# A change to a kernel

A Trainium2 kernel in raw Bass. Each change is traced through the code before it is run; then its result is given, and at the end why.

## The inputs

From the reference program:

~~~python
kernel_name = 'mk_hybrid_d1_jaxref_r8_9dc3aa'
~~~

The reference program's inputs, by name, type and shape:

~~~text
L0_attn_a_x: float32 [4, 512, 128]
L0_attn_a_W_q: float32 [64, 128]
L0_attn_a_W_k: float32 [64, 128]
L0_attn_a_W_v: float32 [1024, 128]
L0_attn_a_W_nudge: float32 [16, 4, 4]
L0_attn_a_chamber_bonus: float32 [16, 16]
L0_attn_a_W_out: float32 [128, 1024]
L0_attn_a_simple_roots: float32 [4, 4]
L0_attn_b_Wq: float32 [128, 128]
L0_attn_b_Wk: float32 [128, 128]
L0_attn_b_Wv: float32 [128, 128]
L0_attn_b_Wo: float32 [128, 128]
L0_attn_b_gn_w: float32 [128]
L0_attn_b_gn_b: float32 [128]
L0_ffn_router_DE: float32 [128, 8]
L0_ffn_w_in_shared_FD: float32 [256, 128]
L0_ffn_w_out_shared_DF: float32 [128, 256]
L0_ffn_w_swiglu_FD: float32 [256, 128]
L0_ffn_w_in_eDF: float32 [8, 128, 256]
L0_ffn_w_swiglu_eDF: float32 [8, 128, 256]
L0_ffn_w_out_eFD: float32 [8, 256, 128]
~~~

## The kernel

This version passes the check below. Parts that the changes do not touch are left out, as marked.

~~~python
import numpy as np
import concourse.bass as bass
from concourse import mybir
from contextlib import ExitStack
def hybrid_block_kernel(nc: bass.Bass, x_in: bass.AP, w_qk: bass.AP, w_qk_rows: bass.AP, fold: bass.AP,
                        w_v: bass.AP, bonus: bass.AP, w_out: bass.AP, ret_qkv: bass.AP, ret_o: bass.AP,
                        gn: bass.AP, router: bass.AP, ffn_in: bass.AP, ffn_out: bass.AP,
                        consts: bass.AP, out: bass.AP, stages: str = "frf"):
    F32 = mybir.dt.float32
    BF16 = mybir.dt.bfloat16
    I32 = mybir.dt.int32
    ALU = mybir.AluOpType
    ACT = mybir.ActivationFunctionType
    AX = mybir.AxisListType
    P = 128
    B, T, D = x_in.shape
    TT = T // P
    NT = B * TT
    H = 16
    HG = 4
    NG = H // HG
    STEPS = B * NG
    J = TT * H
    DK = 4
    DV = w_v.shape[1] // H
    VW = DV + 1
    SLOT = 32
    E = router.shape[1]
    U = E + 1
    FF = ffn_in.shape[1] // (2 * U)
    RD = D // H
    EPS = 1e-5
    NORM2 = 1e-24
    LOW = -3.0e38
    PB = 4
    SPAN = 10 * P
    ctx = ExitStack()
    with ctx:
        def sb(name, shape, dt=F32):
            return ctx.enter_context(nc.sbuf_tensor(name, shape, dt))
        def sem(name):
            return ctx.enter_context(nc.semaphore(name))
        x = sb("x", [P, NT, D])
        cst = sb("cst", [P, consts.shape[1]])
        ident = cst[:, 0:128]
        causal = cst[:, 128:256]
# ... lines 47 to 50 left out
        before = cst[:, 768:832]
        decay128 = cst[:, 832:833]
        identb = sb("identb", [P, P], BF16)
        wff = sb("wff", [P, U, 2 * FF])
        wfo = sb("wfo", [P, U, 2, D])
        wr = sb("wr", [P, E])
        rqkv = sb("rqkv", [P, 3 * D])
        rwo = sb("rwo", [P, D])
        gnw = sb("gnw", [P, 2])
        wproj = sb("wproj", [P, 4 * H * DK])
        wrows = sb("wrows", [H * DK, 2 * D])
        wfold = sb("wfold", [H * DK, 2 * H * DK])
        wv = sb("wv", [P, H * DV])
        wo = sb("wo", [P, 2 * NG, D])
        st6 = sb("st6", [P, TT, 6])
# ... lines 66 to 69 left out
        xn = sb("xn", [P, TT, D])
        xnT = sb("xnT", [P, T])
        big = sb("big", [P, STEPS * TT * HG * VW])
        V = big[:, :].rearrange("p (b g t r w) -> p b g t r w", b=B, g=NG, t=TT, r=HG)
# ... lines 74 to 107 left out
        btab = sb("btab", [P, H, 16])
# ... lines 109 to 112 left out
        bank = [ctx.enter_context(nc.psum_tensor(f"bank{i}", [P, 512], F32)) for i in range(8)]
        names = """loads loads_late consts_ready fold_ready proj_ready xn_ready xn_turned xnT_ready qk_done
# ... lines 115 to 119 left out
            sc_ready m_static m_turned m_copied"""
        S = {n: sem(n) for n in names.split()}
        block = ctx.enter_context(nc.Block())
        def barrier(eng, n):
            eng.drain().then_inc(S["phase"], 1)
            eng.wait_ge(S["phase"], 4 * n)
        FINAL = 4 * (2 + 2 * stages.count('f') + stages.count('r'))
        QB, KB, AVB, SB = bank[6], bank[7], bank[4:6], bank[0:4]
        BLK = [0, 512, 1024, 896]
        CHUNKS = [((0, 0),), ((1, 0), (3, 384)), ((2, 0),)]
        WIDTH = [512, 512, 256]
        ve = nc.vector
# ... lines 132 to 157 left out
        @block.sync
        def _(sp):
            early = ((x[:], x_in.rearrange("b (t p) d -> p (b t) d", p=P)), (cst[:], consts),
                     (wproj[:, 0:2 * H * DK], w_qk), (wrows[:], w_qk_rows), (wfold[:], fold),
                     (btab[:], bonus.partition_broadcast(P)), (wv[:], w_v))
            for dst, src in early:
                sp.dma_start(dst, src).then_inc(S["loads"], 16)
            late = ((wo[:], w_out), (wr[:], router), (wff[:], ffn_in), (wfo[:], ffn_out),
                    (rqkv[:], ret_qkv), (rwo[:], ret_o), (gnw[:], gn))
            for dst, src in late:
                sp.dma_start(dst, src).then_inc(S["loads_late"], 16)
            sp.wait_ge(S["phase"], FINAL)
            sp.dma_start(out.rearrange("b (t p) d -> p (b t) d", p=P), x[:]).then_inc(S["stored"], 16)
            sp.wait_ge(S["stored"], 16)
        def proj_pe(pe):
            te = nc.tensor
            pe.wait_ge(S["loads"], 7 * 16)
            pe.wait_ge(S["consts_ready"], 1)
            te.matmul(bank[0][:, 0:64], wrows[:, 0:D], wfold[:, 0:64], start=True, stop=True)
# ... lines 177 to 272 left out
        def proj_dve(dve):
            dve.wait_ge(S["loads"], 7 * 16)
            ve.tensor_copy(identb[:, :], ident).then_inc(S["consts_ready"], 1)
            for s in (qs, ks):
# ... lines 277 to 357 left out
        def average(pe, te, s, g, tiles=range(TT)):
# ... lines 359 to 425 left out
            def step(s, first=False, final=False):
                exps(s, 1, not first)
                exps(s, 2, not first)
                exps(s, 3, not first)
                if not final:
                    exps(s + 1, 0)
# ... lines 432 to 466 left out
            def add(s):
                dve.wait_ge(S["outed"], s + 1)
                xs_ = x[:, bass.ds((s // NG) * TT, TT), :]
                ve.tensor_tensor(xs_, xs_, KB[:, :].rearrange("p (t d) -> p t d", t=TT), ALU.add)\
                    .then_inc(S["added"], 1)
                ve.drain()
# ... lines 473 to 475 left out
            def outputs(s):
                for c in range(2):
                    dve.wait_ge(S["o_turned"], 2 * s + c + 1)
                    ve.tensor_copy(ot[:, c, :], (QB, KB)[c][:, :]).then_inc(S["o_copied"], 1)
# ... lines 480 to 499 left out
        late = [0]
        def room2(n):
            late[0] += n
            assert late[0] <= STEPS * TT * HG * VW
            return big[:, late[0] - n:late[0]]
        xall = room2(NT * D).rearrange("p (t d) -> p t d", t=NT)
        ghalf = room2(NT * U).rearrange("p (t u) -> p t u", t=NT)
        gsq = room2(NT * U).rearrange("p (t u) -> p t u", t=NT)
        sc = room2(TT * E).rearrange("p (t e) -> p t e", t=TT)
        pair1 = room2(TT * E * E).rearrange("p (t e j) -> p t e j", t=TT, e=E)
        pair2 = room2(TT * E * E).rearrange("p (t e j) -> p t e j", t=TT, e=E)
        rank = room2(TT * E).rearrange("p (t e) -> p t e", t=TT)
        gate = room2(TT * E).rearrange("p (t e) -> p t e", t=TT)
        xstat = room2(D)
        xT = room2(P)
        hT = room2(3 * 2 * P).rearrange("p (n c) -> p n c", n=3)
        hid = room2(3 * 2 * P).rearrange("p (n c) -> p n c", n=3)
        tan = room2(3 * 2 * P).rearrange("p (n c) -> p n c", n=3)
        MID, HTB, OUTB, XTB = bank[0:3], bank[3:6], bank[6], bank[7]
        NU = U * NT
        def route_dve(dve, f):
            with dve.Fori(0, B) as b:
                dve.wait_ge(S["x_turned"], f * B + b + 1)
                layernorm(b, lambda t: xn[:, t, :]).then_inc(S["x_static"], 1)
                ve.drain()
                ve.tensor_copy(xall[:, bass.ds(b * TT, TT), :], xn[:, :, :])
                dve.wait_ge(S["f_scored"], f * B + b + 1)
                ve.tensor_copy(sc[:, :, :], bank[2][:, 0:TT * E].rearrange("p (t e) -> p t e", t=TT))\
                    .then_inc(S["sc_ready"], 1)
                ve.drain()
                for t in range(TT):
                    mine = sc[:, t, :].rearrange("p (e j) -> p e j", j=1).to_broadcast([P, E, E])
                    theirs = sc[:, t:t + 1, :].to_broadcast([P, E, E])
                    ve.tensor_tensor(pair1[:, t], theirs, mine, ALU.is_gt)
                    ve.tensor_tensor(pair2[:, t], theirs, mine, ALU.is_ge)
                ve.drain()
                for t in range(TT):
                    ve.tensor_tensor(pair2[:, t], pair2[:, t], before.rearrange("p (e j) -> p e j", e=E), ALU.mult)
                ve.drain()
                ve.tensor_tensor(pair1[:, :, :, :], pair1[:, :, :, :], pair2[:, :, :, :], ALU.max)
                ve.drain()
                ve.tensor_reduce(rank[:, :, :], pair1[:, :, :, :], AX.X, ALU.add)
                ve.drain()
                ve.tensor_scalar(rank[:, :, :], rank[:, :, :], 2.0, None, ALU.is_lt)
                dve.wait_ge(S["tanh_ready"], B + f * B + b + 1)
                ve.tensor_scalar(gate[:, :, :], gate[:, :, :], 0.25, 0.25, ALU.mult, ALU.add)
                ve.drain()
                gh = ghalf[:, bass.ds(b * TT, TT), 0:E]
                ve.tensor_tensor(rank[:, :, :], gate[:, :, :], rank[:, :, :], ALU.mult)
                ve.drain()
                ve.tensor_copy(gh, rank[:, :, :])
                ve.scalar_tensor_tensor(gsq[:, bass.ds(b * TT, TT), 0:E], rank[:, :, :], 2.0, rank[:, :, :],
                                        ALU.mult, ALU.mult).then_inc(S["f_gated"], 1)
                ve.drain()
        def route_pe(pe, f):
            te = nc.tensor
            if f == 0:
                pe.sem_inc(S["x_turned"], 1)
            with pe.Fori(0, B) as b:
                pe.wait_ge(S["x_static"], f * B + b + 1)
                for t in range(TT):
                    last = te.transpose(bank[0][:, t * P:(t + 1) * P], xn[:, t, :], ident)
                last.then_inc(S["x_turned"], 1)
                pe.wait_ge(S["x_copied"], f * B + b + 1)
                pe.wait_ge(S["f_gated"], f * B + b + 1)
                for t in range(TT):
                    last = te.matmul(bank[2][:, t * E:(t + 1) * E], xnT[:, t * P:(t + 1) * P], wr[:, :],
                                     start=True, stop=True)
                last.then_inc(S["f_scored"], 1)
        def route_act(act, f):
            se = nc.scalar
            with act.Fori(0, B) as b:
                act.wait_ge(S["x_turned"], f * B + b + 2)
                se.activation(xnT[:, :], bank[0][:, :], ACT.Copy).then_inc(S["x_copied"], 1)
                act.wait_ge(S["sc_ready"], f * B + b + 1)
                se.activation(gate[:, :, :], sc[:, :, :], ACT.Tanh, scale=0.5).then_inc(S["tanh_ready"], 1)
        def moe_pe(pe, f):
            te = nc.tensor
            base = f * NU
            def turn_x(t):
                pe.wait_ge(S["m_static"], f * NT + t + 1)
                te.transpose(XTB[:, 0:P], xstat, ident).then_inc(S["m_turned"], 1)
            def mid(t, u):
                if u == 0:
                    pe.wait_ge(S["m_copied"], f * NT + t + 1)
                pe.wait_ge(S["hidden"], base + U * t + u + 1)
                te.matmul(MID[u % 3][:, :], xT, wff[:, u, :], start=True, stop=True).then_inc(S["mids"], 1)
            def turn_h(t, u):
                pe.wait_ge(S["hidden"], base + U * t + u + 4)
                pe.wait_ge(S["h_copied"], base + U * t + u + 1)
                for c in range(2):
                    last = te.transpose(HTB[u % 3][:, c * P:(c + 1) * P], hid[:, u % 3, c * P:(c + 1) * P], ident)
                last.then_inc(S["h_turned"], 1)
            def down(t, u):
                pe.wait_ge(S["h_copied"], base + U * t + u + 4)
                if u == 0:
                    pe.wait_ge(S["f_added"], f * NT + t + 1)
                for c in range(2):
                    last = te.matmul(OUTB[:, 0:D], hT[:, u % 3, c * P:(c + 1) * P], wfo[:, u, c, :],
                                     start=(u == 0 and c == 0), stop=(u == U - 1 and c == 1))
                if u == U - 1:
                    last.then_inc(S["f_out"], 1)
            def tile(t, first=False, final=False):
                for u in range(U):
                    mid(t, u)
                    for k, fn in ((2, turn_h), (3, down)):
                        if u >= k:
                            fn(t, u - k)
                        elif not first:
                            fn(t - 1, U + u - k)
                    if u == 5 and not final:
                        turn_x(t + 1)
            turn_x(0)
            tile(0, first=True)
            with pe.Fori(1, NT - 1) as t:
                tile(t)
            tile(NT - 1, final=True)
            turn_h(NT - 1, U - 2)
            down(NT - 1, U - 3)
            turn_h(NT - 1, U - 1)
            down(NT - 1, U - 2)
            down(NT - 1, U - 1)
        def moe_act(act, f):
            se = nc.scalar
            base = f * NU
            if f == 0:
                act.sem_inc(S["h_copied"], 3)
            def tanh(t, u):
                act.wait_ge(S["mids"], base + U * t + u + 1)
                se.activation(tan[:, u % 3, :], MID[u % 3][:, 0:FF], ACT.Tanh, scale=ghalf[:, t, u:u + 1])\
                    .then_inc(S["tanhs"], 1)
            def copy_h(t, u):
                act.wait_ge(S["h_turned"], base + U * t + u + 1)
                se.activation(hT[:, u % 3, :], HTB[u % 3][:, 0:2 * P], ACT.Copy).then_inc(S["h_copied"], 1)
            def copy_x(t):
                act.wait_ge(S["m_turned"], f * NT + t + 1)
                se.activation(xT, XTB[:, 0:P], ACT.Copy).then_inc(S["m_copied"], 1)
            def tile(t, first=False, final=False):
                for u in range(U):
                    tanh(t, u)
                    if u == U - 1 and not final:
                        copy_x(t + 1)
                    if u >= 2:
                        copy_h(t, u - 2)
                    elif not first:
                        copy_h(t - 1, U + u - 2)
            copy_x(0)
            tile(0, first=True)
            with act.Fori(1, NT - 1) as t:
                tile(t)
            tile(NT - 1, final=True)
            copy_h(NT - 1, U - 2)
            copy_h(NT - 1, U - 1)
        def moe_dve(dve, f):
            base = f * NU
            if f == 0:
                dve.sem_inc(S["hidden"], 3)
                dve.sem_inc(S["f_added"], 1)
            def hide(t, u):
                dve.wait_ge(S["tanhs"], base + U * t + u + 1)
                m = MID[u % 3]
                ve.scalar_tensor_tensor(tan[:, u % 3, :], tan[:, u % 3, :], 1.0, m[:, 0:FF], ALU.add, ALU.mult)
                ve.drain()
                ve.scalar_tensor_tensor(hid[:, u % 3, :], tan[:, u % 3, :], gsq[:, t, u:u + 1], m[:, FF:2 * FF],
                                        ALU.mult, ALU.mult).then_inc(S["hidden"], 1)
            def add(t):
                dve.wait_ge(S["f_out"], f * NT + t + 1)
                ve.tensor_tensor(x[:, t, :], x[:, t, :], OUTB[:, 0:D], ALU.add).then_inc(S["f_added"], 1)
            def tile(t, first=False):
                for u in range(U):
                    hide(t, u)
                    if u == 1 and not first:
                        add(t - 1)
            tile(0, first=True)
            with dve.Fori(1, NT) as t:
                tile(t)
            add(NT - 1)
        def moe_pool(pool, f):
            ge = nc.gpsimd
            ge.tensor_copy(xstat, xall[:, 0, :]).then_inc(S["m_static"], 1)
            with pool.Fori(1, NT) as t:
                pool.wait_ge(S["m_turned"], f * NT + t)
                ge.tensor_copy(xstat, xall[:, t, :]).then_inc(S["m_static"], 1)
        late[0] = 0
# ... lines 684 to 803 left out
        def retain_act(act):
            se = nc.scalar
            with act.Fori(0, B) as b:
# ... lines 807 to 816 left out
                for t in range(TT):
                    act.wait_ge(S["r_summed"], b * TT + t + 1)
                    se.activation(y[:, t * P:(t + 1) * P], bank[7][:, 0:D], ACT.Copy).then_inc(S["r_ycopied"], 1)
        @block.tensor
        def _(pe):
            proj_pe(pe)
            barrier(pe, 1)
            attn_pe(pe)
            barrier(pe, 2)
            n, f = 2, 0
            for st in stages:
                if st == "f":
                    route_pe(pe, f)
                    barrier(pe, n + 1)
                    moe_pe(pe, f)
                    n, f = n + 2, f + 1
                else:
                    retain_pe(pe)
                    n += 1
                barrier(pe, n)
        @block.scalar
        def _(act):
            proj_act(act)
            barrier(act, 1)
            attn_act(act)
            barrier(act, 2)
            n, f = 2, 0
            for st in stages:
                if st == "f":
                    route_act(act, f)
                    barrier(act, n + 1)
                    moe_act(act, f)
                    n, f = n + 2, f + 1
                else:
                    retain_act(act)
                    n += 1
                barrier(act, n)
        @block.gpsimd
        def _(pool):
            proj_pool(pool)
            barrier(pool, 1)
            attn_pool(pool)
            barrier(pool, 2)
            n, f = 2, 0
            for st in stages:
                if st == "f":
                    barrier(pool, n + 1)
                    moe_pool(pool, f)
                    n, f = n + 2, f + 1
                else:
                    n += 1
                barrier(pool, n)
        @block.vector
        def _(dve):
            proj_dve(dve)
            barrier(dve, 1)
            attn_dve(dve)
            barrier(dve, 2)
            n, f = 2, 0
            for st in stages:
                if st == "f":
                    if f == 0:
                        dve.sem_inc(S["f_gated"], 1)
                    ve.memset(ghalf[:, :, E:U].rearrange("p t u -> p (t u)"), 0.5)
                    ve.memset(gsq[:, :, E:U].rearrange("p t u -> p (t u)"), 0.5)
                    route_dve(dve, f)
                    barrier(dve, n + 1)
                    moe_dve(dve, f)
                    n, f = n + 2, f + 1
                else:
                    retain_dve(dve)
                    n += 1
                barrier(dve, n)
def host_layout(i):
    H, DK, D, P, E = 16, 4, 128, 128, 8
# ... lines 892 to 897 left out
    fold = np.zeros((H * DK, 2 * H * DK), np.float32)
    for h in range(H):
        s = slice(h * DK, (h + 1) * DK)
        fold[s, s] = f("L0_attn_a_W_nudge")[h]
# ... lines 902 to 919 left out
    c = [np.eye(P), np.arange(P)[:, None] <= np.arange(P)[None, :], same / 8.0, same * (ch[:, None] ** P),
# ... lines 921 to 923 left out
         (np.arange(D)[:, None] // 8 % 4 == np.arange(4)[None, :])]
    a["consts"] = np.concatenate([np.asarray(m, np.float32) for m in c], 1)
    return {n: np.ascontiguousarray(v) for n, v in a.items()}
def kernel(**inputs):
    import concourse.bacc as _bacc
    from concourse.bass_utils import run_bass_kernel_spmd as _run
    arrays = host_layout(inputs)
    nc = _bacc.Bacc("TRN2", target_bir_lowering=False, num_devices=1)
    args = [nc.dram_tensor(f"in_{n}", v.shape, mybir.dt.from_np(v.dtype), kind="ExternalInput").ap()
            for n, v in arrays.items()]
    res = nc.dram_tensor("out_0", arrays["x_in"].shape, mybir.dt.float32, kind="ExternalOutput").ap()
    hybrid_block_kernel(nc, *args, res)
    r = _run(nc, [{f"in_{n}": v for n, v in arrays.items()}], core_ids=[0])
    return r.results[0]["out_0"]
~~~

## The check

Each version is built for the chip and then run in the instruction-level simulator with its race detector on. The run must end, and the outputs must be finite and agree with the reference within bounds. A version can fail by a data race, a semaphore race, a deadlock, NaN or inf, wrong values, a read of memory that it has not written, or a refusal by the build. The simulator fills memory that was never written with NaN and refuses most reads of bytes that still belong to an earlier tile.

## Change 1, to the kernel above

~~~diff
--- before.py
+++ after.py
@@ -34,6 +34,8 @@
     LOW = -3.0e38
     PB = 4
     SPAN = 10 * P
+    xg = nc.dram_tensor("slot_rows", (40 * P, D + 2), F32, kind="Internal").ap()
+    yg = nc.dram_tensor("slot_results", (40 * P, D), F32, kind="Internal").ap()
     ctx = ExitStack()
     with ctx:
         def sb(name, shape, dt=F32):
@@ -62,6 +64,11 @@
         wfold = sb("wfold", [H * DK, 2 * H * DK])
         wv = sb("wv", [P, H * DV])
         wo = sb("wo", [P, 2 * NG, D])
+        slots = sb("slots", [P, 2 * NT], I32)
+        expert = sb("expert", [P, 40], I32)
+        ints = sb("ints", [P, E], I32)
+        ones = sb("ones", [P, P])
+        zrow = sb("zrow", [P, D + 2])
         st6 = sb("st6", [P, TT, 6])
         mv = sb("mv", [P, TT, 2])
         nv = sb("nv", [P, 2 * J])
@@ -117,8 +124,12 @@
             f_scored f_gated x_static x_turned x_copied mids tanhs hidden h_turned h_copied f_out f_added
             r_ln r_turned r_xT r_qkv r_decayed r_opT
             r_op r_scored r_masked r_kv r_state r_summed r_ycopied r_yT r_stats r_avg r_z r_out r_added stored seen
-            sc_ready m_static m_turned m_copied"""
+            x_kept picked topped counted gated routed mapped scattered zeroed zero_set
+            u_turned u_copied downs y_copied"""
         S = {n: sem(n) for n in names.split()}
+        loaded = [sem(f"loaded{k}") for k in range(4)]
+        stored_y = [sem(f"stored_y{k}") for k in range(4)]
+        fetched = [sem(f"fetched{b}") for b in range(B)]
         block = ctx.enter_context(nc.Block())
         def barrier(eng, n):
             eng.drain().then_inc(S["phase"], 1)
@@ -155,20 +166,6 @@
                 last = ve.tensor_scalar(outs(t), x[:, b * TT + t, :], mv[:, t, 0:1], ny[:, t:t + 1],
                                         ALU.subtract, ALU.mult)
             return last
-        @block.sync
-        def _(sp):
-            early = ((x[:], x_in.rearrange("b (t p) d -> p (b t) d", p=P)), (cst[:], consts),
-                     (wproj[:, 0:2 * H * DK], w_qk), (wrows[:], w_qk_rows), (wfold[:], fold),
-                     (btab[:], bonus.partition_broadcast(P)), (wv[:], w_v))
-            for dst, src in early:
-                sp.dma_start(dst, src).then_inc(S["loads"], 16)
-            late = ((wo[:], w_out), (wr[:], router), (wff[:], ffn_in), (wfo[:], ffn_out),
-                    (rqkv[:], ret_qkv), (rwo[:], ret_o), (gnw[:], gn))
-            for dst, src in late:
-                sp.dma_start(dst, src).then_inc(S["loads_late"], 16)
-            sp.wait_ge(S["phase"], FINAL)
-            sp.dma_start(out.rearrange("b (t p) d -> p (b t) d", p=P), x[:]).then_inc(S["stored"], 16)
-            sp.wait_ge(S["stored"], 16)
         def proj_pe(pe):
             te = nc.tensor
             pe.wait_ge(S["loads"], 7 * 16)
@@ -272,6 +269,8 @@
                 ve.tensor_copy(d[:, :, s:s + width], src.rearrange("p (j w) -> p j w", w=width))
         def proj_dve(dve):
             dve.wait_ge(S["loads"], 7 * 16)
+            ve.memset(ones[:, :], 1.0)
+            ve.memset(zrow[:, :], 0.0).then_inc(S["zero_set"], 1)
             ve.tensor_copy(identb[:, :], ident).then_inc(S["consts_ready"], 1)
             for s in (qs, ks):
                 ve.memset(s[:, :, :].rearrange("p s n -> p (s n)"), 0.0)
@@ -497,189 +496,323 @@
             step(STEPS - 1, final=True)
             outputs(STEPS - 1)
             add(STEPS - 1)
+        RW = D + 2
+        NB = 4
+        NS = -(-((2 * NT * P + E * (P - 1)) // P) // NB) * NB
         late = [0]
         def room2(n):
             late[0] += n
             assert late[0] <= STEPS * TT * HG * VW
             return big[:, late[0] - n:late[0]]
-        xall = room2(NT * D).rearrange("p (t d) -> p t d", t=NT)
-        ghalf = room2(NT * U).rearrange("p (t u) -> p t u", t=NT)
-        gsq = room2(NT * U).rearrange("p (t u) -> p t u", t=NT)
-        sc = room2(TT * E).rearrange("p (t e) -> p t e", t=TT)
-        pair1 = room2(TT * E * E).rearrange("p (t e j) -> p t e j", t=TT, e=E)
-        pair2 = room2(TT * E * E).rearrange("p (t e j) -> p t e j", t=TT, e=E)
-        rank = room2(TT * E).rearrange("p (t e) -> p t e", t=TT)
-        gate = room2(TT * E).rearrange("p (t e) -> p t e", t=TT)
-        xstat = room2(D)
-        xT = room2(P)
-        hT = room2(3 * 2 * P).rearrange("p (n c) -> p n c", n=3)
-        hid = room2(3 * 2 * P).rearrange("p (n c) -> p n c", n=3)
-        tan = room2(3 * 2 * P).rearrange("p (n c) -> p n c", n=3)
-        MID, HTB, OUTB, XTB = bank[0:3], bank[3:6], bank[6], bank[7]
-        NU = U * NT
+        back = room2(NT * 2 * D).rearrange("p (t k d) -> p t k d", t=NT, k=2)
+        shared_room = late[0]
+        rows = room2(2 * NT * RW).rearrange("p (k t w) -> p k t w", k=2, t=NT)
+        sc = room2(NT * E).rearrange("p (t e) -> p t e", t=NT)
+        pair1 = room2(NT * E * E).rearrange("p (t e j) -> p t e j", t=NT, e=E)
+        pair2 = room2(NT * E * E).rearrange("p (t e j) -> p t e j", t=NT, e=E)
+        rank = room2(NT * E).rearrange("p (t e) -> p t e", t=NT)
+        pick = [room2(NT * E).rearrange("p (t e) -> p t e", t=NT) for _ in range(3)]
+        tmpe = room2(NT * E).rearrange("p (t e) -> p t e", t=NT)
+        tots = room2(NT * E)
+        cums = room2(NT * E)
+        prev = room2(E)
+        ntile = room2(E)
+        tend = room2(E)
+        tbase = room2(E)
+        top = room2(2 * NT).rearrange("p (k t) -> p k t", k=2)
+        gts = room2(2 * NT).rearrange("p (k t) -> p k t", k=2)
+        slotf = room2(2 * NT)
+        exf = room2(NS)
+        tileno = cst[:, 837:837 + NS]
+        assert late[0] - shared_room <= 9000
+        late[0] = shared_room + 2 * NT * RW
+        xs = room2(NB * RW).rearrange("p (n w) -> p n w", n=NB)
+        xT = room2(NB * P).rearrange("p (n c) -> p n c", n=NB)
+        tan = room2(NB * FF).rearrange("p (n c) -> p n c", n=NB)
+        hid = room2(NB * FF).rearrange("p (n c) -> p n c", n=NB)
+        hT = room2(NB * FF).rearrange("p (n c) -> p n c", n=NB)
+        ys = room2(NB * D).rearrange("p (n c) -> p n c", n=NB)
+        MID, XTB, HTB, OUTB = bank[0:4], bank[4], bank[5], bank[6]
         def route_dve(dve, f):
             with dve.Fori(0, B) as b:
-                dve.wait_ge(S["x_turned"], f * B + b + 1)
+                dve.wait_ge(S["x_kept"], f * B + b + 1)
                 layernorm(b, lambda t: xn[:, t, :]).then_inc(S["x_static"], 1)
                 ve.drain()
-                ve.tensor_copy(xall[:, bass.ds(b * TT, TT), :], xn[:, :, :])
-                dve.wait_ge(S["f_scored"], f * B + b + 1)
-                ve.tensor_copy(sc[:, :, :], bank[2][:, 0:TT * E].rearrange("p (t e) -> p t e", t=TT))\
-                    .then_inc(S["sc_ready"], 1)
-                ve.drain()
-                for t in range(TT):
-                    mine = sc[:, t, :].rearrange("p (e j) -> p e j", j=1).to_broadcast([P, E, E])
-                    theirs = sc[:, t:t + 1, :].to_broadcast([P, E, E])
-                    ve.tensor_tensor(pair1[:, t], theirs, mine, ALU.is_gt)
-                    ve.tensor_tensor(pair2[:, t], theirs, mine, ALU.is_ge)
-                ve.drain()
-                for t in range(TT):
-                    ve.tensor_tensor(pair2[:, t], pair2[:, t], before.rearrange("p (e j) -> p e j", e=E), ALU.mult)
-                ve.drain()
-                ve.tensor_tensor(pair1[:, :, :, :], pair1[:, :, :, :], pair2[:, :, :, :], ALU.max)
-                ve.drain()
-                ve.tensor_reduce(rank[:, :, :], pair1[:, :, :, :], AX.X, ALU.add)
-                ve.drain()
-                ve.tensor_scalar(rank[:, :, :], rank[:, :, :], 2.0, None, ALU.is_lt)
-                dve.wait_ge(S["tanh_ready"], B + f * B + b + 1)
-                ve.tensor_scalar(gate[:, :, :], gate[:, :, :], 0.25, 0.25, ALU.mult, ALU.add)
-                ve.drain()
-                gh = ghalf[:, bass.ds(b * TT, TT), 0:E]
-                ve.tensor_tensor(rank[:, :, :], gate[:, :, :], rank[:, :, :], ALU.mult)
-                ve.drain()
-                ve.tensor_copy(gh, rank[:, :, :])
-                ve.scalar_tensor_tensor(gsq[:, bass.ds(b * TT, TT), 0:E], rank[:, :, :], 2.0, rank[:, :, :],
-                                        ALU.mult, ALU.mult).then_inc(S["f_gated"], 1)
-                ve.drain()
+            dve.wait_ge(S["f_scored"], (f + 1) * B)
+            ve.tensor_copy(sc[:, :, :], bank[2][:, 0:NT * E].rearrange("p (t e) -> p t e", t=NT))
+            ve.drain()
+            for t in range(NT):
+                mine = sc[:, t, :].rearrange("p (e j) -> p e j", j=1).to_broadcast([P, E, E])
+                theirs = sc[:, t:t + 1, :].to_broadcast([P, E, E])
+                ve.tensor_tensor(pair1[:, t], theirs, mine, ALU.is_gt)
+                ve.tensor_tensor(pair2[:, t], theirs, mine, ALU.is_ge)
+            ve.drain()
+            beforeb = before.rearrange("p (t c) -> p t c", t=1).to_broadcast([P, NT, E * E])
+            flat1 = pair1[:, :, :, :].rearrange("p t e j -> p t (e j)")
+            flat2 = pair2[:, :, :, :].rearrange("p t e j -> p t (e j)")
+            ve.tensor_tensor(flat2, flat2, beforeb, ALU.mult)
+            ve.drain()
+            ve.tensor_tensor(flat1, flat1, flat2, ALU.max)
+            ve.drain()
+            ve.tensor_reduce(rank[:, :, :], pair1[:, :, :, :], AX.X, ALU.add)
+            ve.drain()
+            ve.tensor_scalar(pick[2][:, :, :], rank[:, :, :], 2.0, None, ALU.is_lt).then_inc(S["picked"], 1)
+            ve.tensor_scalar(pick[0][:, :, :], rank[:, :, :], 1.0, None, ALU.is_lt)
+            ve.tensor_scalar(pick[1][:, :, :], rank[:, :, :], 1.0, None, ALU.is_equal)
+            ve.drain()
+            for k in range(2):
+                ve.tensor_tensor(tmpe[:, :, :], pick[k][:, :, :], sc[:, :, :], ALU.mult)
+                ve.drain()
+                last = ve.tensor_reduce(top[:, k, :], tmpe[:, :, :], AX.X, ALU.add)
+                ve.drain()
+            last.then_inc(S["topped"], 1)
+            dve.wait_ge(S["counted"], f + 1)
+            ve.tensor_copy(tots.rearrange("p (e t) -> p e t", e=E),
+                           bank[3][:, 0:NT * E].rearrange("p (t e) -> p e t", t=NT))
+            ve.drain()
+            ve.tensor_tensor_scan(cums, tots, tots, 0.0, ALU.add, ALU.bypass)
+            ve.drain()
+            ends = cums.rearrange("p (e t) -> p e t", e=E)[:, :, NT - 1]
+            ve.memset(prev[:, 0:1], 0.0)
+            ve.tensor_copy(prev[:, 1:E], ends[:, 0:E - 1])
+            ve.drain()
+            ve.tensor_tensor(cums, cums, tots, ALU.subtract)
+            ve.drain()
+            totl = tots.rearrange("p (e t) -> p e t", e=E)[:, :, NT - 1]
+            ve.tensor_tensor(ntile, ends, totl, ALU.add)
+            ve.drain()
+            ve.tensor_tensor(ntile, ntile, prev, ALU.subtract)
+            ve.drain()
+            ve.tensor_scalar(ints[:, 0:E], ntile, float(P - 1), None, ALU.add)
+            ve.drain()
+            ve.tensor_scalar(ints[:, 0:E], ints[:, 0:E], 7, None, ALU.arith_shift_right)
+            ve.drain()
+            ve.tensor_copy(ntile, ints[:, 0:E])
+            ve.drain()
+            ve.tensor_tensor_scan(tend, ntile, ntile, 0.0, ALU.add, ALU.bypass)
+            ve.drain()
+            ve.tensor_tensor(tbase, tend, ntile, ALU.subtract)
+            ve.drain()
+            ve.scalar_tensor_tensor(tbase, tbase, float(P), prev, ALU.mult, ALU.subtract)
+            ve.drain()
+            ve.tensor_scalar(tbase, tbase, -1.0, None, ALU.add)
+            ve.drain()
+            cumv = cums.rearrange("p (e t) -> p e t", e=E)
+            ve.tensor_tensor(cumv, cumv, tbase.rearrange("p (e t) -> p e t", t=1).to_broadcast([P, E, NT]), ALU.add)
+            ve.drain()
+            ve.tensor_tensor(tmpe[:, :, :], bank[4][:, 0:NT * E].rearrange("p (t e) -> p t e", t=NT),
+                             cums.rearrange("p (e t) -> p t e", e=E), ALU.add)
+            ve.drain()
+            for k in range(2):
+                ve.tensor_tensor(pick[k][:, :, :], pick[k][:, :, :], tmpe[:, :, :], ALU.mult)
+            ve.drain()
+            for k in range(2):
+                ve.tensor_reduce(slotf[:, k * NT:(k + 1) * NT], pick[k][:, :, :], AX.X, ALU.add)
+            ve.drain()
+            ve.tensor_copy(slots[:, :], slotf)
+            dve.wait_ge(S["gated"], f + 1)
+            ve.tensor_scalar(gts[:, :, :], gts[:, :, :], 0.25, 0.25, ALU.mult, ALU.add)
+            ve.drain()
+            dve.wait_ge(S["x_kept"], (f + 1) * B + 1)
+            ve.tensor_copy(rows[:, :, :, D], gts[:, :, :])
+            ve.scalar_tensor_tensor(rows[:, :, :, D + 1], gts[:, :, :], 2.0, gts[:, :, :], ALU.mult, ALU.mult)\
+                .then_inc(S["routed"], 1)
+            for e in range(E):
+                ve.drain()
+                if e == 0:
+                    ve.tensor_scalar(exf, tileno, tend[:, 0:1], None, ALU.is_ge)
+                elif e < E - 1:
+                    ve.scalar_tensor_tensor(exf, tileno, tend[:, e:e + 1], exf, ALU.is_ge, ALU.add)
+            ve.drain()
+            ve.tensor_copy(expert[:, :], exf).then_inc(S["mapped"], 1)
+            ve.drain()
         def route_pe(pe, f):
             te = nc.tensor
-            if f == 0:
-                pe.sem_inc(S["x_turned"], 1)
             with pe.Fori(0, B) as b:
                 pe.wait_ge(S["x_static"], f * B + b + 1)
                 for t in range(TT):
                     last = te.transpose(bank[0][:, t * P:(t + 1) * P], xn[:, t, :], ident)
                 last.then_inc(S["x_turned"], 1)
                 pe.wait_ge(S["x_copied"], f * B + b + 1)
-                pe.wait_ge(S["f_gated"], f * B + b + 1)
-                for t in range(TT):
-                    last = te.matmul(bank[2][:, t * E:(t + 1) * E], xnT[:, t * P:(t + 1) * P], wr[:, :],
+                for t in range(TT):
+                    last = te.matmul(bank[2][:, bass.ds((b * TT + t) * E, E)], xnT[:, t * P:(t + 1) * P], wr[:, :],
                                      start=True, stop=True)
                 last.then_inc(S["f_scored"], 1)
+            pe.wait_ge(S["picked"], f + 1)
+            either = pick[2][:, :, :].rearrange("p t e -> p (t e)")
+            te.matmul(bank[3][:, 0:NT * E], ones[:, :], either, start=True, stop=True)
+            te.matmul(bank[4][:, 0:NT * E], causal, either, start=True, stop=True).then_inc(S["counted"], 1)
         def route_act(act, f):
             se = nc.scalar
+            if f == 0:
+                act.sem_inc(S["x_kept"], 1)
             with act.Fori(0, B) as b:
-                act.wait_ge(S["x_turned"], f * B + b + 2)
+                act.wait_ge(S["x_turned"], f * B + b + 1)
                 se.activation(xnT[:, :], bank[0][:, :], ACT.Copy).then_inc(S["x_copied"], 1)
-                act.wait_ge(S["sc_ready"], f * B + b + 1)
-                se.activation(gate[:, :, :], sc[:, :, :], ACT.Tanh, scale=0.5).then_inc(S["tanh_ready"], 1)
-        def moe_pe(pe, f):
+                for k in range(2):
+                    last = se.activation(rows[:, k, bass.ds(b * TT, TT), 0:D], xn[:, :, :], ACT.Copy)
+                last.then_inc(S["x_kept"], 1)
+            act.wait_ge(S["topped"], f + 1)
+            se.activation(gts[:, :, :], top[:, :, :], ACT.Tanh, scale=0.5).then_inc(S["gated"], 1)
+        def scatter_pool(pool, f):
+            pool.wait_ge(S["routed"], f + 1)
+            pool.wait_ge(S["zeroed"], 16)
+            for t in range(NT):
+                for k in range(2):
+                    c = k * NT + t
+                    nc.gpsimd.indirect_dma_start(xg[:, :], bass.IndirectOffsetOnAxis(slots[:, c:c + 1], 0),
+                                                 rows[:, k, t, :], None).then_inc(S["scattered"], 16)
+        def fetch_pool(pool, f):
+            for k in range(NB):
+                pool.wait_ge(stored_y[k], 16 * ((f + 1) * NS // NB + 1))
+            for t in range(NT):
+                for k in range(2):
+                    c = k * NT + t
+                    nc.gpsimd.indirect_dma_start(back[:, t, k, :], None, yg[:, :],
+                                                 bass.IndirectOffsetOnAxis(slots[:, c:c + 1], 0))\
+                        .then_inc(fetched[t // TT], 16)
+        def fetch_dve(dve, f):
+            for b in range(B):
+                dve.wait_ge(fetched[b], 16 * 2 * TT * (f + 1))
+                for k in range(2):
+                    ve.tensor_tensor(x[:, b * TT:(b + 1) * TT, :], x[:, b * TT:(b + 1) * TT, :],
+                                     back[:, b * TT:(b + 1) * TT, k, :], ALU.add)
+                    ve.drain()
+        def units_of(f):
+            at = f * (NT + NS)
+            return ((at, NT // NB, True), (at + NT, NS // NB, False))
+        def unit_loop(eng, turns, slot):
+            for k in range(NB):
+                slot(0, k, True, False)
+            with eng.Fori(1, turns - 1) as i:
+                for k in range(NB):
+                    slot(i, k, False, False)
+            for k in range(NB):
+                slot(turns - 1, k, False, True)
+        def ago(i, k, d):
+            return (i, k - d) if k >= d else (i - 1, k - d + NB)
+        def units_sp(sp, f):
+            for base, turns, shared in units_of(f):
+                if shared:
+                    sp.wait_ge(S["routed"], f + 1)
+                else:
+                    sp.wait_ge(S["scattered"], 16 * 2 * NT * (f + 1))
+                with sp.Fori(0, turns) as i:
+                    for k in range(NB):
+                        j = i * NB + k
+                        sp.wait_ge(S["hidden"], base + j + 1)
+                        src = rows[:, 0, j, :] if shared else xg[bass.ds(j * P, P), :]
+                        sp.dma_start(xs[:, k, :], src).then_inc(loaded[k], 16)
+        def units_pe(pe, f):
             te = nc.tensor
-            base = f * NU
-            def turn_x(t):
-                pe.wait_ge(S["m_static"], f * NT + t + 1)
-                te.transpose(XTB[:, 0:P], xstat, ident).then_inc(S["m_turned"], 1)
-            def mid(t, u):
-                if u == 0:
-                    pe.wait_ge(S["m_copied"], f * NT + t + 1)
-                pe.wait_ge(S["hidden"], base + U * t + u + 1)
-                te.matmul(MID[u % 3][:, :], xT, wff[:, u, :], start=True, stop=True).then_inc(S["mids"], 1)
-            def turn_h(t, u):
-                pe.wait_ge(S["hidden"], base + U * t + u + 4)
-                pe.wait_ge(S["h_copied"], base + U * t + u + 1)
-                for c in range(2):
-                    last = te.transpose(HTB[u % 3][:, c * P:(c + 1) * P], hid[:, u % 3, c * P:(c + 1) * P], ident)
-                last.then_inc(S["h_turned"], 1)
-            def down(t, u):
-                pe.wait_ge(S["h_copied"], base + U * t + u + 4)
-                if u == 0:
-                    pe.wait_ge(S["f_added"], f * NT + t + 1)
-                for c in range(2):
-                    last = te.matmul(OUTB[:, 0:D], hT[:, u % 3, c * P:(c + 1) * P], wfo[:, u, c, :],
-                                     start=(u == 0 and c == 0), stop=(u == U - 1 and c == 1))
-                if u == U - 1:
-                    last.then_inc(S["f_out"], 1)
-            def tile(t, first=False, final=False):
-                for u in range(U):
-                    mid(t, u)
-                    for k, fn in ((2, turn_h), (3, down)):
-                        if u >= k:
-                            fn(t, u - k)
-                        elif not first:
-                            fn(t - 1, U + u - k)
-                    if u == 5 and not final:
-                        turn_x(t + 1)
-            turn_x(0)
-            tile(0, first=True)
-            with pe.Fori(1, NT - 1) as t:
-                tile(t)
-            tile(NT - 1, final=True)
-            turn_h(NT - 1, U - 2)
-            down(NT - 1, U - 3)
-            turn_h(NT - 1, U - 1)
-            down(NT - 1, U - 2)
-            down(NT - 1, U - 1)
-        def moe_act(act, f):
+            for base, turns, shared in units_of(f):
+                if not shared:
+                    pe.wait_ge(S["mapped"], f + 1)
+                def which(i, k):
+                    if shared:
+                        return U - 1
+                    return pe.value_load(expert[0:1, bass.ds(i * NB + k, 1)], min_val=0, max_val=E - 1)
+                def turn_x(i, k):
+                    pe.wait_ge(loaded[k], 16 * (base // NB + i + 1))
+                    te.transpose(XTB[:, 0:P], xs[:, k, 0:D], ident).then_inc(S["u_turned"], 1)
+                def mid(i, k, w):
+                    pe.wait_ge(S["u_copied"], base + i * NB + k + 1)
+                    pe.wait_ge(S["hidden"], base + i * NB + k + 1)
+                    te.matmul(MID[k][:, :], xT[:, k, :], wff[:, w, :], start=True, stop=True)\
+                        .then_inc(S["mids"], 1)
+                def turn_h(i, k):
+                    pe.wait_ge(S["hidden"], base + i * NB + k + 1 + NB)
+                    pe.wait_ge(S["h_copied"], base + i * NB + k + 1)
+                    for c in range(2):
+                        last = te.transpose(HTB[:, c * P:(c + 1) * P], hid[:, k, c * P:(c + 1) * P], ident)
+                    last.then_inc(S["h_turned"], 1)
+                def down(i, k, w):
+                    pe.wait_ge(S["h_copied"], base + i * NB + k + 2)
+                    pe.wait_ge(S["y_copied"], base + i * NB + k + 1)
+                    for c in range(2):
+                        last = te.matmul(OUTB[:, 0:D], hT[:, k, c * P:(c + 1) * P], wfo[:, w, c, :],
+                                         start=(c == 0), stop=(c == 1))
+                    last.then_inc(S["downs"], 1)
+                def slot(i, k, first, final):
+                    if k < NB - 1:
+                        turn_x(i, k + 1)
+                    elif not final:
+                        turn_x(i + 1, 0)
+                    mid(i, k, which(i, k))
+                    if not first or k >= 2:
+                        turn_h(*ago(i, k, 2))
+                    if not first or k >= 3:
+                        down(*ago(i, k, 3), which(*ago(i, k, 3)))
+                turn_x(0, 0)
+                unit_loop(pe, turns, slot)
+                turn_h(turns - 1, NB - 2)
+                down(turns - 1, NB - 3, which(turns - 1, NB - 3))
+                turn_h(turns - 1, NB - 1)
+                down(turns - 1, NB - 2, which(turns - 1, NB - 2))
+                down(turns - 1, NB - 1, which(turns - 1, NB - 1))
+        def units_act(act, f):
             se = nc.scalar
-            base = f * NU
             if f == 0:
-                act.sem_inc(S["h_copied"], 3)
-            def tanh(t, u):
-                act.wait_ge(S["mids"], base + U * t + u + 1)
-                se.activation(tan[:, u % 3, :], MID[u % 3][:, 0:FF], ACT.Tanh, scale=ghalf[:, t, u:u + 1])\
-                    .then_inc(S["tanhs"], 1)
-            def copy_h(t, u):
-                act.wait_ge(S["h_turned"], base + U * t + u + 1)
-                se.activation(hT[:, u % 3, :], HTB[u % 3][:, 0:2 * P], ACT.Copy).then_inc(S["h_copied"], 1)
-            def copy_x(t):
-                act.wait_ge(S["m_turned"], f * NT + t + 1)
-                se.activation(xT, XTB[:, 0:P], ACT.Copy).then_inc(S["m_copied"], 1)
-            def tile(t, first=False, final=False):
-                for u in range(U):
-                    tanh(t, u)
-                    if u == U - 1 and not final:
-                        copy_x(t + 1)
-                    if u >= 2:
-                        copy_h(t, u - 2)
-                    elif not first:
-                        copy_h(t - 1, U + u - 2)
-            copy_x(0)
-            tile(0, first=True)
-            with act.Fori(1, NT - 1) as t:
-                tile(t)
-            tile(NT - 1, final=True)
-            copy_h(NT - 1, U - 2)
-            copy_h(NT - 1, U - 1)
-        def moe_dve(dve, f):
-            base = f * NU
+                act.sem_inc(S["h_copied"], 1)
+                for k in range(NB):
+                    act.sem_inc(stored_y[k], 16)
+            for base, turns, shared in units_of(f):
+                def copy_h(i, k):
+                    act.wait_ge(S["h_turned"], base + i * NB + k + 1)
+                    se.activation(hT[:, k, :], HTB[:, 0:FF], ACT.Copy).then_inc(S["h_copied"], 1)
+                def store(i, k):
+                    act.wait_ge(S["y_copied"], base + i * NB + k + 2)
+                    act.dma_start(yg[bass.ds((i * NB + k) * P, P), :], ys[:, k, :]).then_inc(stored_y[k], 16)
+                def slot(i, k, first, final):
+                    act.wait_ge(S["mids"], base + i * NB + k + 1)
+                    se.activation(tan[:, k, :], MID[k][:, 0:FF], ACT.Tanh, scale=0.5 if shared else xs[:, k, D:D + 1])\
+                        .then_inc(S["tanhs"], 1)
+                    if not first or k >= 2:
+                        copy_h(*ago(i, k, 2))
+                    if not first and not shared:
+                        store(i - 1, k)
+                unit_loop(act, turns, slot)
+                copy_h(turns - 1, NB - 2)
+                copy_h(turns - 1, NB - 1)
+                if not shared:
+                    for k in range(NB):
+                        store(turns - 1, k)
+        def units_dve(dve, f):
             if f == 0:
-                dve.sem_inc(S["hidden"], 3)
-                dve.sem_inc(S["f_added"], 1)
-            def hide(t, u):
-                dve.wait_ge(S["tanhs"], base + U * t + u + 1)
-                m = MID[u % 3]
-                ve.scalar_tensor_tensor(tan[:, u % 3, :], tan[:, u % 3, :], 1.0, m[:, 0:FF], ALU.add, ALU.mult)
-                ve.drain()
-                ve.scalar_tensor_tensor(hid[:, u % 3, :], tan[:, u % 3, :], gsq[:, t, u:u + 1], m[:, FF:2 * FF],
-                                        ALU.mult, ALU.mult).then_inc(S["hidden"], 1)
-            def add(t):
-                dve.wait_ge(S["f_out"], f * NT + t + 1)
-                ve.tensor_tensor(x[:, t, :], x[:, t, :], OUTB[:, 0:D], ALU.add).then_inc(S["f_added"], 1)
-            def tile(t, first=False):
-                for u in range(U):
-                    hide(t, u)
-                    if u == 1 and not first:
-                        add(t - 1)
-            tile(0, first=True)
-            with dve.Fori(1, NT) as t:
-                tile(t)
-            add(NT - 1)
-        def moe_pool(pool, f):
-            ge = nc.gpsimd
-            ge.tensor_copy(xstat, xall[:, 0, :]).then_inc(S["m_static"], 1)
-            with pool.Fori(1, NT) as t:
-                pool.wait_ge(S["m_turned"], f * NT + t)
-                ge.tensor_copy(xstat, xall[:, t, :]).then_inc(S["m_static"], 1)
+                dve.sem_inc(S["hidden"], NB)
+                dve.sem_inc(S["y_copied"], 1)
+            for base, turns, shared in units_of(f):
+                def copy_x(i, k):
+                    dve.wait_ge(S["u_turned"], base + i * NB + k + 1)
+                    ve.tensor_copy(xT[:, k, :], XTB[:, 0:P]).then_inc(S["u_copied"], 1)
+                def hide(i, k):
+                    dve.wait_ge(S["tanhs"], base + i * NB + k + 1)
+                    ve.scalar_tensor_tensor(tan[:, k, :], tan[:, k, :], 1.0, MID[k][:, 0:FF], ALU.add, ALU.mult)
+                    ve.drain()
+                    ve.scalar_tensor_tensor(hid[:, k, :], tan[:, k, :], 0.5 if shared else xs[:, k, D + 1:D + 2],
+                                            MID[k][:, FF:2 * FF], ALU.mult, ALU.mult).then_inc(S["hidden"], 1)
+                def result(i, k):
+                    dve.wait_ge(S["downs"], base + i * NB + k + 1)
+                    if shared:
+                        xj = x[:, i * NB + k, :]
+                        ve.tensor_tensor(xj, xj, OUTB[:, 0:D], ALU.add).then_inc(S["y_copied"], 1)
+                    else:
+                        dve.wait_ge(stored_y[k], 16 * (f * NS // NB + i + 1))
+                        ve.tensor_copy(ys[:, k, :], OUTB[:, 0:D]).then_inc(S["y_copied"], 1)
+                def slot(i, k, first, final):
+                    if k < NB - 1:
+                        copy_x(i, k + 1)
+                    elif not final:
+                        copy_x(i + 1, 0)
+                    if not first or k >= 1:
+                        hide(*ago(i, k, 1))
+                    if not first or k >= 3:
+                        result(*ago(i, k, 3))
+                copy_x(0, 0)
+                unit_loop(dve, turns, slot)
+                hide(turns - 1, NB - 1)
+                for k in range(NB - 3, NB):
+                    result(turns - 1, k)
         late[0] = 0
         qkv = room2(TT * 3 * D).rearrange("p (t c) -> p t c", t=TT)
         qT = room2(T)
@@ -817,6 +950,25 @@
                 for t in range(TT):
                     act.wait_ge(S["r_summed"], b * TT + t + 1)
                     se.activation(y[:, t * P:(t + 1) * P], bank[7][:, 0:D], ACT.Copy).then_inc(S["r_ycopied"], 1)
+        @block.sync
+        def _(sp):
+            early = ((x[:], x_in.rearrange("b (t p) d -> p (b t) d", p=P)), (cst[:], consts),
+                     (wproj[:, 0:2 * H * DK], w_qk), (wrows[:], w_qk_rows), (wfold[:], fold),
+                     (btab[:], bonus.partition_broadcast(P)), (wv[:], w_v))
+            for dst, src in early:
+                sp.dma_start(dst, src).then_inc(S["loads"], 16)
+            sp.wait_ge(S["zero_set"], 1)
+            sp.dma_start(xg.rearrange("(j p) w -> p j w", p=P),
+                         bass.AP(zrow[:, :].tensor, zrow[:, :].offset, [zrow[:, :].ap[0], [0, NS], [1, D + 2]])).then_inc(S["zeroed"], 16)
+            late = ((wo[:], w_out), (wr[:], router), (wff[:], ffn_in), (wfo[:], ffn_out),
+                    (rqkv[:], ret_qkv), (rwo[:], ret_o), (gnw[:], gn))
+            for dst, src in late:
+                sp.dma_start(dst, src).then_inc(S["loads_late"], 16)
+            for f in range(stages.count("f")):
+                units_sp(sp, f)
+            sp.wait_ge(S["phase"], FINAL)
+            sp.dma_start(out.rearrange("b (t p) d -> p (b t) d", p=P), x[:]).then_inc(S["stored"], 16)
+            sp.wait_ge(S["stored"], 16)
         @block.tensor
         def _(pe):
             proj_pe(pe)
@@ -828,7 +980,7 @@
                 if st == "f":
                     route_pe(pe, f)
                     barrier(pe, n + 1)
-                    moe_pe(pe, f)
+                    units_pe(pe, f)
                     n, f = n + 2, f + 1
                 else:
                     retain_pe(pe)
@@ -845,7 +997,7 @@
                 if st == "f":
                     route_act(act, f)
                     barrier(act, n + 1)
-                    moe_act(act, f)
+                    units_act(act, f)
                     n, f = n + 2, f + 1
                 else:
                     retain_act(act)
@@ -861,7 +1013,8 @@
             for st in stages:
                 if st == "f":
                     barrier(pool, n + 1)
-                    moe_pool(pool, f)
+                    scatter_pool(pool, f)
+                    fetch_pool(pool, f)
                     n, f = n + 2, f + 1
                 else:
                     n += 1
@@ -875,13 +1028,10 @@
             n, f = 2, 0
             for st in stages:
                 if st == "f":
-                    if f == 0:
-                        dve.sem_inc(S["f_gated"], 1)
-                    ve.memset(ghalf[:, :, E:U].rearrange("p t u -> p (t u)"), 0.5)
-                    ve.memset(gsq[:, :, E:U].rearrange("p t u -> p (t u)"), 0.5)
                     route_dve(dve, f)
                     barrier(dve, n + 1)
-                    moe_dve(dve, f)
+                    units_dve(dve, f)
+                    fetch_dve(dve, f)
                     n, f = n + 2, f + 1
                 else:
                     retain_dve(dve)
@@ -921,7 +1071,8 @@
          ch[None, :] ** tok / np.sqrt(8.0), ch[None, :] ** -tok,
          np.broadcast_to((np.arange(E)[None, :] < np.arange(E)[:, None]).reshape(1, -1), (P, E * E)),
          ch[:, None] ** P,
-         (np.arange(D)[:, None] // 8 % 4 == np.arange(4)[None, :])]
+         (np.arange(D)[:, None] // 8 % 4 == np.arange(4)[None, :]),
+         np.broadcast_to(np.arange(40)[None, :], (P, 40))]
     a["consts"] = np.concatenate([np.asarray(m, np.float32) for m in c], 1)
     return {n: np.ascontiguousarray(v) for n, v in a.items()}
 def kernel(**inputs):
~~~

### Trace

**Step 1. The diff, hunk by hunk.**
- DRAM: `xg` (40·P rows of D+2) and `yg` (40·P rows of D).
- SBUF: `slots`, `expert` and `ints` (I32), `ones`, `zrow`.
- Semaphores: the old gating and turning ones go. In come `x_kept`, `picked`, `topped`, `counted`, `gated`, `routed`, `mapped`, `scattered`, `zeroed`, `zero_set`, `u_turned`, `u_copied`, `downs`, `y_copied`, plus lists `loaded`, `stored_y`, `fetched`.
- The sync block moves down; it gains the zero fill and `units_sp`.
- `proj_dve`: memsets of `ones` and `zrow`.
- `big` is laid out anew. Routing covers all tiles at once, with banks 0, 2, 3, 4.
- `moe_*` becomes `scatter_pool`, `fetch_pool`, `fetch_dve` and `units_*`, with `MID` = banks 0 to 3, `XTB` = bank 4, `HTB` = bank 5, `OUTB` = bank 6.
- `consts` gains 40 columns.

**Step 2. Sizes.** TT = 4, since `xnT` [P, T] is copied from one whole 512-column bank. With `expert` 40 wide, B = 4 fits: NT = 16, (4096 + 1016)//128 = 39, rounded up to NS = 40. FF = 256, as `MID` is split at FF and 2·FF. `back` takes 4096 floats and `rows` 32·130 = 4160. The routing scratch is 3240, so the assertion compares 7400 with 9000. The unit buffers are 520 + 512 + 3·1024 + 512 = 4616, ending at 12872. With DV = 64 (two 128-column chunks per group of four heads) `big` holds 16·4·4·65 = 16640. That fits. New SBUF tensors and constants add about 1.5 KB per partition, and the total cannot be formed from the printed lines.

**Step 3. Constants.** `decay128` is column 832 and the next piece is 4 wide (833 to 836), so `tileno = cst[:, 837:837 + NS]` lands on the new `arange(40)`.

**Step 4. Routing handshakes.** `x_kept` starts at 1. DVE waits `f * B + b + 1`, so layernorm b overwrites `xn` only after ACT kept b−1, and ACT itself waited on `x_turned`. Could the `xnT` copy of b+1 overtake the matmuls of b? ACT waits for the transposes of b+1, which follow those matmuls on PE; the Trainium skill's TensorE page says matmuls complete in program order. `counted` sits on the later of two matmuls, covering banks 3 and 4 alike.

**Step 5. Slot arithmetic.** `cums` is an inclusive scan over (e, t). `prev` is saved before `cums - tots`. After it, `ends` is exclusive, and adding `totl` restores the inclusive end; subtracting `prev` gives each expert's count. Shifting (count + 127) by 7 gives tiles. `tbase` = first tile·128 − prev − 1, and the causal product counts from 1, so the first row of an expert gets its base exactly. `exf` counts seven ends, at most 7. Gates: 0.25·tanh + 0.25 and 2g² match the old `ghalf` and `gsq`.

**Step 6. SP outside the barrier.** SP can load `xs` as soon as `routed` arrives in f = 1 (`hidden` is already 60, and 57 to 60 are wanted). Does `xs` touch live routing scratch? Its 520 floats cover `sc` and the front of `pair1`, both last read before `routed`. `tend` and `exf` lie far beyond. No overlap with a live read.

**Step 7. DRAM traffic.** Scatter waits for `zeroed` and `routed`; SP loads from `xg` only at `16 * 2 * NT * (f + 1)`, the full total. Padding rows therefore hold zeros or old finite rows. `stored_y[k]` starts at 16 and gets ten stores, and `fetch_pool` waits for 16·11 in f = 0. `result` waits for the previous store of slot k, so just one store per semaphore is in flight. `loaded[k]` is likewise reissued only after `hidden` for unit j−4. All 40 tiles of `yg` are written before the gather.

**Step 8. Unit buffers with four slots.** With j = 4i + k: `mid` waits for `hidden` of j−4, which frees `MID[k]` and `tan[k]`. `hT[k]` is rewritten after `turn_h(j)`, which PE issues after `down(j-4)`. `xT[k]` is rewritten after `turn_x(j)`, issued after `mid(j-4)`.

**Step 9. Single banks.** `HTB`: `turn_h(j)` waits `h_copied >= base + j + 1` with a start of 1, so the copy of j−1 is done. `OUTB`: `down(j)` waits `y_copied >= base + j + 1`, also started at 1, so result j−1 is out. Which line does the same for `XTB`?

~~~python
pe.wait_ge(loaded[k], 16 * (base // NB + i + 1))
te.transpose(XTB[:, 0:P], xs[:, k, 0:D], ident).then_inc(S["u_turned"], 1)
~~~

DVE reads the same columns in `ve.tensor_copy(xT[:, k, :], XTB[:, 0:P])`. The destination carries no k. `turn_x` waits on nothing from DVE.

**Step 10. First trips.** PE issues `turn_x(0, 0)`, then `slot(0, 0)` opens with `turn_x(0, 1)`. That needs `loaded[1] >= 16`. SP issued this load at `hidden >= 2`, met by the initial 4. Only afterwards does `mid(0, 0)` wait for `u_copied >= 1`. So the transpose of unit 1 writes bank 4 while `copy_x(0, 0)`, released by `u_turned >= 1`, may be reading it or may not have started.

**Step 11. Middle and last trips.** Before `turn_x` of j+1, PE's latest `u_copied` wait is in `mid` of j−1, covering the copy of j−1 only. Might another wait cover the copy of j? `turn_h(j-3)` needs the hide of j−3, which DVE does in slot j−2, whereas the copy of j is in slot j−1. `down(j-4)` needs result j−5, also in slot j−2. `loaded` for j+1 needs the hide of j−3. None covers it, and the same gap stands at j+1 = 39 of the routed loop.

**Step 12. Remaining points.** Liveness: `down(j-3)` in PE slot j needs the ACT copy from slot j−1 and result j−4 from DVE slot j−1; each points backwards, so no cycle. The indexed `wff[:, w, :]` follows `mapped`. The Trainium skill does not say how many registers `value_load` may hold, and nothing printed shows a refusal.

**Step 13. Weighing.** The gap on `XTB` is present in every unit, starting with units 0 and 1. A PE write and a DVE read of the same bank and bytes have no ordering, the case which the skill's PSUM page calls a collision with wrong data on readers. An overwritten transpose could also give wrong values, but the unordered pair is met first with the race detector on. The forecast is a data race on bank 4 between `turn_x` of the next unit and `copy_x` of the current one.

Verdict before the run: it fails with a data race (chance of passing: 5 in 100).

### Result

The version failed with a data race.

~~~text
PsumBankConflict: PSUM bank conflict (core 0): PE WRITE(bank4) and the earlier DVE READ(bank4) both use PSUM bank 4, partitions 0-31, and nothing orders them: the earlier instruction is DVE instruction #784 and engine PE is only synchronized with DVE instructions through #783.
Prior Instruction I-5000 : DVE TensorCopy wait:S[u_turned]>=1 out=[dt.float32@big_set+8776:[[16640, 128], [1, 128]]] in=[dt.float32@bank4_set:[[512, 128], [1, 128]]]  update:S[u_copied]++1
Current Instruction I-962 :  PE Matmult wait:S[loaded1]>=16 out=[dt.float32@bank4_set:[[512, 128], [1, 128]]] in=[dt.float32@cst_set:[[877, 128], [1, 128]], dt.float32@big_set+8386:[[16640, 128], [1, 128]]] start_tensor_calc=True stop_tensor_calc=True is_transpose=True tile_size=(128, 128) tile_position=(0, 0)  update:S[u_turned]++1
~~~

## Trying a fix

Steps 9 to 11 found it: current I-962, waiting `loaded1` >= 16, is `turn_x(0, 1)`; prior I-5000, DVE #784, is `copy_x(0, 0)`. PE knows DVE only through #783. Its own transpose must await the previous unit's `u_copied`, which counts from 0, so without + 1.

~~~diff
--- before.py
+++ after.py
@@ -714,4 +714,5 @@
                     return pe.value_load(expert[0:1, bass.ds(i * NB + k, 1)], min_val=0, max_val=E - 1)
                 def turn_x(i, k):
+                    pe.wait_ge(S["u_copied"], base + i * NB + k)
                     pe.wait_ge(loaded[k], 16 * (base // NB + i + 1))
                     te.transpose(XTB[:, 0:P], xs[:, k, 0:D], ident).then_inc(S["u_turned"], 1)
~~~

Before unit j is transposed, `base + j` copies are done, so bank 4 has been read; for the first unit of all the wait is for 0. No cycle arises: inside a loop DVE issues `copy_x` of j-1 in slot j-2, behind the hide of j-4 and the result of j-6, which PE already serves; at the routed loop's start the first `copy_x` is behind the shared loop's last hide and results, whose `mid` and `down` PE has already issued. `HTB` and `OUTB` have such waits. The remaining risk is a hidden fault in the scans, the indexed weights or the scatter, which the run had not yet fully exercised. Chance of passing: 80 in 100.

The patched version passed the check.

The run bears out the cause: the ordering wait on `u_copied` was all that was missing for the check. It does not show a chip's behaviour, as the patched version was not run on a chip. The patch cures the fault. It gives up the overlap of one unit's copy with the next unit's transpose, which a single `XTB` bank cannot allow anyway. In `slot`, placing `turn_x` after `mid` would also close the gap (not run).

## Why change 1 failed

The rule comes from the message, and the Trainium skill's PSUM page agrees: two engines that access one bank and quadrant at the same time collide, and readers mostly get wrong data. A chip would be exposed to that and to an overwritten transpose (not run).

The old kernel also had one `XTB`, but its next `turn_x` came at `u == 5`, long after `mid(t, 0)` had waited for `m_copied`.

The trace in hindsight. The forecast was right. Steps 9 and 10 decided it, naming the exact pair in the message; step 11 ruled out indirect cover.

Step 1 is false in "the old gating and turning ones go": the printed diff takes `sc_ready`, `m_static`, `m_turned` and `m_copied` out of `names`, while `f_gated`, `x_turned` and `h_turned` stay. Step 13's "present in every unit" holds only in that each unit takes part in an unordered pair. The copy of the last unit of each loop is covered: `mid` of unit 15, and of unit 39, waits for that unit's own copy before the next loop's `turn_x(0, 0)`. The gap lies between neighbours within a loop, 15 pairs in the shared loop and 39 in the routed one.

The `cst` row of 877 confirms 837 + 40, and the `big` row of 16640 and offsets 8386 and 8776 confirm the layout of step 2. The pass of the patched version settles, for the check, the liveness and `value_load` doubts of step 12.

To carry over. When a software pipeline issues the next unit's PE write ahead of the current unit's matmul, check that a wait at or before that write on PE covers the last read of its PSUM bank by another engine; a wait in a later matmul comes too late.
